# A change to a kernel

A Trainium2 kernel in raw Bass for eight cores. Each change is traced through the code before it is run; then its result is given, and at the end why.

## The inputs

From the reference program:

~~~python
kernel_name = 'mk_seq_preln_d1_jaxref_1024_af4056'
def setup_inputs(seed: int = 0):
    np.random.seed(seed)
    _w = jnp.asarray
    def _L0_attn_setup():
        import jax, jax.numpy as jnp
        import numpy as np
        import math
        HIDDEN = 1024
        HEADS = 16
        HEAD = HIDDEN // HEADS
        B, N = (2, 2048)
        NEG_INF = -10000.0
        key = jax.random.key(seed)
        k1, k2, k3, k4, k5 = jax.random.split(key, 5)
        s = 1.0 / math.sqrt(HIDDEN)
        return {'encodings': jax.random.normal(k1, (B, N, HIDDEN), dtype=jnp.float32), 'attn_w': jax.random.uniform(k2, (3 * HIDDEN, HIDDEN), minval=-s, maxval=s, dtype=jnp.float32), 'attn_b': jax.random.uniform(k3, (3 * HIDDEN,), minval=-s, maxval=s, dtype=jnp.float32), 'out_w': jax.random.uniform(k4, (HIDDEN, HIDDEN), minval=-s, maxval=s, dtype=jnp.float32), 'out_b': jax.random.uniform(k5, (HIDDEN,), minval=-s, maxval=s, dtype=jnp.float32)}
    _L0_attn_in = _L0_attn_setup()
    def _L0_ffn_setup():
        import jax, jax.numpy as jnp
        import numpy as np
        D_MODEL = 1024
        M = 64
        INNER = 16
        key = jax.random.key(seed)
        ks = jax.random.split(key, 9)
        def init(k, shape, fan_in):
            bound = 1.0 / np.sqrt(fan_in)
            return jax.random.uniform(k, shape, jnp.float32, -bound, bound)
        x = jax.random.normal(ks[0], (16, 4096, D_MODEL), dtype=jnp.float32)
        Win = init(ks[1], (D_MODEL, M), D_MODEL)
        bin_ = init(ks[2], (M,), D_MODEL)
        W1 = init(ks[3], (M, INNER), 1)
        b1 = init(ks[4], (M, INNER), 1)
        W2 = init(ks[5], (M, INNER), INNER)
        b2 = init(ks[6], (M,), INNER)
        Wout = init(ks[7], (M, D_MODEL), M)
        bout = init(ks[8], (D_MODEL,), M)
        return {'x': x, 'Win': Win, 'bin_': bin_, 'W1': W1, 'b1': b1, 'W2': W2, 'b2': b2, 'Wout': Wout, 'bout': bout}
    _L0_ffn_in = _L0_ffn_setup()
    _d = {
        "L0_attn_encodings": _L0_attn_in["encodings"],
        "L0_attn_attn_w": _L0_attn_in["attn_w"],
        "L0_attn_attn_b": _L0_attn_in["attn_b"],
        "L0_attn_out_w": _L0_attn_in["out_w"],
        "L0_attn_out_b": _L0_attn_in["out_b"],
        "L0_ffn_Win": _L0_ffn_in["Win"],
        "L0_ffn_bin_": _L0_ffn_in["bin_"],
        "L0_ffn_W1": _L0_ffn_in["W1"],
        "L0_ffn_b1": _L0_ffn_in["b1"],
        "L0_ffn_W2": _L0_ffn_in["W2"],
        "L0_ffn_b2": _L0_ffn_in["b2"],
        "L0_ffn_Wout": _L0_ffn_in["Wout"],
        "L0_ffn_bout": _L0_ffn_in["bout"],
    }
    _x0 = _d["L0_attn_encodings"]
    _d["L0_attn_encodings"] = jax.random.normal(jax.random.fold_in(jax.random.key(seed), 1), (32, 2048, 1024), dtype=_x0.dtype)
    del _x0
    return _d
~~~

## The kernel

This version passes the check below. Parts that the changes do not touch are left out, as marked.

~~~python
import numpy as np
import ml_dtypes
import concourse.bass as bass
import concourse.mybir as mybir
from concourse.bass_utils import run_bass_kernel_spmd
from contextlib import ExitStack
from collections import namedtuple
F32 = mybir.dt.float32
BF16 = mybir.dt.bfloat16
AF = mybir.ActivationFunctionType
ALU = mybir.AluOpType
NSEQ = 4
T = 2048
D = 1024
NH = 16
NP = 8
NG = 4
QB = 512
Step = namedtuple("Step", "kind i a b c0 c1")
PSF_KINDS = ("QK", "V", "OP", "SC", "FC", "WO", "BR")
def rounds_of(i):
    nkt = 4 * (i % NG + 1)
    return [(i, h, k0, k0 == 0, k0 + 4 == nkt) for h in range(NH) for k0 in range(0, nkt, 4)]
def slot_place(diag, j):
    if not diag:
        return (0, 0, 512), (512, 0, 512)
    return ((0, 0, 512), (512, 128, 384)) if j == 0 else ((256, 256, 256), (512, 384, 128))
def tokens(i, nst):
    epi, nx = i - 1, i + 1
    has_n, has_e = nx < nst, 0 <= epi < nst
    C, H = [], []
    def chain(kind, st, a=0, b=0, side=()):
        C.append((kind, st, a, b, 0, list(side)))
    def after(n, *side):
        C[min(n, len(C) - 1)][5].extend(side)
    if i == 0:
        for u in (1, 2, 3):
            for k in range(2):
                chain("QK", 0, u, k)
        for t in range(4):
            chain("V", 0, t, 1)
        for u in (4, 5, 6, 7):
            for k in range(2):
                chain("QK", 0, u, k)
        lead = len(C)
    elif i < nst:
        for t in range(4):
            chain("V", i, t, 1)
        for k in range(2):
            chain("QK", i, 7, k)
        lead = len(C)
    else:
        lead = 0
    op0 = len(C)
    if has_e:
        for t in range(4):
            for r in range(2):
                chain("OP", epi, t, r)
    if has_n:
        for u in range(3):
            for k in range(2):
                chain("QK", nx, u, k)
    if has_n:
        for t in range(2):
            chain("V", nx, t, 0)
    sc = len(C)
    if has_e:
        chain("SC", epi)
    if has_n:
        for t in range(2, 4):
            chain("V", nx, t, 0)
        for k in range(2):
            chain("QK", nx, 3, k)
    if has_e:
        chain("FC", epi)
        for t in range(4):
            for r in range(2):
                H.append(("WO", epi, t, r, len(C) + (t if has_n else 0), []))
    if has_n:
        for u in range(4, 7):
            for k in range(2):
                chain("QK", nx, u, k)
    if i == 0:
        for r in range(2):
            chain("BR", 0, r, 0)
    def first_half(st, at):
        after(at, ("LS", st, 0, 0), ("LS", st, 0, 1))
        after(at + 2, ("LR", st, 0, 0))
        after(at + 3, ("LN", st, 0, 0), ("LX", st, 2, 0))
        after(at + 4, ("LN", st, 0, 1), ("LX", st, 3, 0))
    if has_n:
# ... lines 92 to 98 left out
        for t in (2, 3):
            after(lead + 2 if has_e else lead - 1, ("LN", nx, 0, t), ("T1", nx, t, 0))
        if nx + 1 < nst:
            after(lead + 5, ("LX", nx + 1, 0, 0), ("LX", nx + 1, 1, 0))
            first_half(nx + 1, len(C) - 6)
    if has_e:
        for t in range(4):
            after((1, 2, lead, lead + 1)[t] if has_n else 0, ("LXR", epi, t, 0))
            for h in range(2):
                after(max(lead - 1, 0) + 2 * t + h if has_n else 0, ("XB", epi, t, h))
            after(op0 + 2 * t + 1, ("LS", epi, 1, t))
        after(op0 + 5, ("LR", epi, 1, 0))
        after(op0 + 6, ("LN", epi, 1, 0), ("T2", epi, 0, 0), ("LN", epi, 1, 1), ("T2", epi, 1, 0))
        after(min(op0 + 9, sc - 1), ("LR", epi, 1, 1))
        after(min(op0 + 10, sc - 1), ("LN", epi, 1, 2), ("T2", epi, 2, 0), ("LN", epi, 1, 3), ("T2", epi, 3, 0))
        for j in range(8):
            after(sc + (j // 2 if has_n else 0), ("RE", epi, j, 0))
    return C, H
PART = 2
MM_US = 0.216
SLOTS = (2, 2, 2, 2)
EVEN = (1, 1, 0.5, 0.5)
def round_us(r):
    even = EVEN[r[0] % NG]
    if r[4]:
        return 0.576, 10 * 0.029, 1.20 + even * 0.642
    return 0.688, 16 * 0.029, 1.842
def plan(nst):
    out = []
    def add(kind, i, a=0, b=0, c0=0, c1=8):
        out.append(Step(kind, i, a, b, c0, c1))
    def put(tok, c0=0, c1=8):
        kind, st, a, b, _, side = tok
        add(kind, st, a, b, c0, c1)
        if c1 == 8:
            for k in side:
                add(*k)
# ... lines 136 to 153 left out
    for i in range(nst + 1):
        C, H = tokens(i, nst)
# ... lines 156 to 161 left out
        def take_short():
            nonlocal nh, spent
            if nh < len(H) and H[nh][4] <= nc_:
                put(H[nh])
                nh += 1
                spent += MM_US
                return True
            return False
        def take_part():
            nonlocal nc_, at, spent
            if nc_ >= len(C):
                return False
            put(C[nc_], at, at + PART)
            spent += PART * MM_US
            at += PART
            if at == 8:
                nc_, at = nc_ + 1, 0
            return True
# ... lines 180 to 204 left out
class Waiter:
    def __init__(self, engine):
        self.engine = engine
        self.seen = {}
    def wait_ge(self, sem, value):
        if value > self.seen.get(sem.num, 0):
            self.engine.wait_ge(sem, value)
            self.seen[sem.num] = value
def build_program(nseq=NSEQ):
    nc = bass.Bass(target_bir_lowering=False, dynamic_dma_scratch_size=2048)
    def din(name, shape, dt=F32):
        return nc.dram_tensor(name, shape, dt, kind="ExternalInput").ap()
    x_h = din("x", [nseq, T, D])
    out_h = nc.dram_tensor("out", [nseq, T, D], F32, kind="ExternalOutput").ap()
    wqk_h = din("wqk_p", [NP, 128, 2048])
    wv_h = din("wv_r", [2, 128, 4096])
    ow_h = din("ow_r", [2, 128, 4096])
    bqk_h = din("bqk", [128, 16])
    bv_h = din("bv_t", [128, 8])
    ob_h = din("ob_row", [1, D])
    win_h = din("win2", [D, 128])
# ... lines 226 to 229 left out
    fmat_h = din("fmat", [D, 64])
    wout_h = din("wout_aug", [65, D])
    tril_h = din("tril", [128, 128], BF16)
    nst = nseq * NG
    steps = plan(nst)
    rounds = [r for i in range(nst) for r in rounds_of(i)]
    with ExitStack() as st:
        def sb(name, shape, dt):
            return st.enter_context(nc.sbuf_tensor(name, shape, dt))
        s_wqk = sb("s_wqk", [128, NP * 2048], BF16)
        s_wv = sb("s_wv", [128, 2 * 4096], BF16)
        s_ow = sb("s_ow", [128, 2 * 4096], BF16)
        s_win = sb("s_win", [128, 8 * 128], BF16)
        s_fmat = sb("s_fmat", [128, 8 * 64], BF16)
        s_wout = sb("s_wout", [65, 1024], BF16)
        s_k = sb("s_k", [128, NP * T], BF16)
        s_v = sb("s_v", [128, 16 * NH * 65], BF16)
        s_q = sb("s_q", [128, NP * QB], BF16)
        s_qx = sb("s_qx", [128, NP * QB], BF16)
        s_kst = [sb(f"s_kst{k}", [128, QB], BF16) for k in range(2)]
        s_xlnT = sb("s_xlnT", [128, 8 * QB], BF16)
        s_ct = [sb(f"s_ct{i}", [128, 8 * QB], BF16) for i in range(2)]
        s_probs = [sb(f"s_probs{i}", [128, 1024], BF16) for i in range(4)]
        s_xl = [sb(f"s_xl{i}", [128, 1024], F32) for i in range(2)]
        s_xr = [sb(f"s_xr{i}", [128, 1024], F32) for i in range(4)]
        s_xln = [[sb(f"s_xln{i}{k}", [128, 1024], BF16) for k in range(2)] for i in range(2)]
        s_combn = [sb(f"s_combn{k}", [128, 512], BF16) for k in range(2)]
        s_g = sb("s_g", [65, 512], BF16)
        s_s = s_xln[1][1][:, :].bitcast(F32)
        s_ob = sb("s_ob", [128, 1024], BF16)
        s_tril = sb("s_tril", [128, 128], BF16)
        s_bqk = sb("s_bqk", [128, 16], F32)
        s_w1 = sb("s_w1", [128, 8], F32)
        s_b1 = sb("s_b1", [128, 8], F32)
        s_bin = sb("s_bin", [128, 1], F32)
        s_b2 = sb("s_b2", [64, 1], F32)
        s_eps = sb("s_eps", [128, 1], F32)
        s_st = [sb(f"s_st{i}", [128, 48], F32) for i in range(2)]
        s_mv = [sb(f"s_mv{i}", [128, 8], F32) for i in range(2)]
        s_rs = [sb(f"s_rs{i}", [128, 4], F32) for i in range(2)]
        s_rc = [sb(f"s_rc{k}", [128, 4], F32) for k in range(2)]
        psS = st.enter_context(nc.psum_tensor("psS", [128, 3072], F32))
        psO = st.enter_context(nc.psum_tensor("psO", [128, 512], F32))
        psF0 = st.enter_context(nc.psum_tensor("psF", [128, 512], F32))
        psF = [psF0[:, :], psS[:, 2048:2560], psS[:, 2560:3072]]
        ones = s_xr[0][:, 512:1024].bitcast(BF16)
        bvb = s_xr[0][:, :].bitcast(BF16)
        obr = s_xr[1][:, :].bitcast(BF16)
        bank, nth, ended, used = {}, {}, [-3, -2, -1], [0, 0, 0]
        slot, after_exp, after_chain, chain_exp = {}, {}, {}, {}
        slot_used, slot_exp = [-3, -2, -1], [0, 0, 0]
        third, open_ = False, set()
        for pos, s in enumerate(steps):
            if s.kind == "S":
                third = SLOTS[s.i % NG] == 3
                for j in range(2):
                    ring = [k for k in range(3) if k < 2 or (third and not open_ & {1, 2})]
                    k = min(ring, key=lambda r: slot_used[r])
                    slot[s.a, j], after_exp[s.a, j] = k, slot_exp[k]
                    after_chain[s.a, j] = used[1:] if k == 2 else (0, 0)
                    slot_used[k], slot_exp[k] = 2 * pos + j, 2 * s.a + j + 1
            elif s.kind in PSF_KINDS:
                key = s[:4]
                if s.c0 == 0:
                    f = min([b for b in range(1 if third else 3) if b not in open_], key=lambda b: ended[b])
                    bank[key], nth[key] = f, used[f]
                    chain_exp[key] = slot_exp[2] if f else 0
                    used[f] += 1
                    open_.add(f)
                if s.c1 == 8:
                    ended[bank[key]] = pos
                    open_.discard(bank[key])
        masks_before, m_ = [], 0
        for r in rounds:
            masks_before.append(m_)
            m_ += 2 if r[4] else 0
        def on_act(s):
            return s.kind in ("QK", "V") and s.i % NG in (1, 2) and s.i > 0
        def sem(name):
            return st.enter_context(nc.semaphore(name))
        full = [sem(f"psF{f}_full") for f in range(3)]
        free = [sem(f"psF{f}_free") for f in range(3)]
        scored, expd, masked = sem("scored"), sem("expd"), sem("masked")
        attended, recipd, normed = sem("attended"), sem("recipd"), sem("normed")
        stat = [sem(f"stat{k}") for k in range(2)]
        mean = [sem(f"mean{k}") for k in range(2)]
        lnd = [sem(f"lnvar{k}") for k in range(2)]
        rstd = [sem(f"rstd{k}") for k in range(2)]
        xlnd = [sem(f"xln{k}") for k in range(2)]
        relud, biased = sem("relud"), sem("biased")
        xt_in = [sem(f"xlnT_from{k}") for k in range(2)]
        x2t_in = [sem(f"x2lnT_from{k}") for k in range(2)]
        ct_in = [sem(f"ct_from{k}") for k in range(2)]
        q_in = [sem(f"q_from{k}") for k in range(2)]
        k_in = [sem(f"k_from{k}") for k in range(2)]
        consts, init = sem("consts_in"), sem("init_done")
        ld_xl = [sem(f"xl{t}_in") for t in range(2)]
        ld_xr = [sem(f"xr{t}_in") for t in range(4)]
        stored = [sem(f"out{t}_stored") for t in range(4)]
        ld_wqk = [sem(f"wqk{u}_in") for u in range(NP)]
        ld_wv = [sem(f"wv{r}_in") for r in range(2)]
        ld_ow = [sem(f"ow{r}_in") for r in range(2)]
        ld_ffn, ld_row = sem("ffn_in"), sem("bias_rows_in")
        blk = st.enter_context(nc.Block())
        def tok0(i):
            return divmod(i, NG)[0], divmod(i, NG)[1] * QB
        def token_cols(buf, t):
            return buf[:, :].rearrange("p (c t) -> p c t", c=8)[:, :, t * 128:(t + 1) * 128]
        def psum_ready(w, key):
            w.wait_ge(full[bank[key]], nth[key] + 1)
        def out_of_psum(w, key):
            w.wait_ge(free[bank[key]], nth[key] + 1)
        def x_source(i, t):
            return (s_xr[t], ld_xr[t], 16) if i == 0 and t >= 2 else (
                s_xl[t % 2], ld_xl[t % 2], 16 * (1 if i == 0 else 2 * i + t // 2))
        def sync(e):
            w = Waiter(e)
            for s in steps:
# ... lines 348 to 356 left out
                elif s.kind == "LXR":
# ... lines 358 to 365 left out
                    sq, o = tok0(i)
                    e.dma_start(s_xr[t][:, :], x_h[sq, o + t * 128:o + (t + 1) * 128, :]).then_inc(ld_xr[t], 16)
                elif s.kind == "T1":
                    w.wait_ge(xlnd[0], 4 * i + t + 1)
                    if i:
                        for q in range(4):
                            psum_ready(w, ("V", i - 1, q, 1))
                        for k in range(2):
                            psum_ready(w, ("QK", i - 1, 7, k))
                    e.dma_start_transpose(token_cols(s_xlnT, t), s_xln[0][t % 2][:, :]).then_inc(xt_in[t % 2], 16)
                elif s.kind == "T2":
                    w.wait_ge(xlnd[1], 4 * i + t + 1)
                    for r in range(2):
                        psum_ready(w, ("OP", i, t, r))
                    e.dma_start_transpose(token_cols(s_ct[i % 2], t),
                                          s_xln[1][t % 2][:, :]).then_inc(x2t_in[t % 2], 16)
                elif s.kind == "CT":
                    unit = i * NP + t
# ... lines 384 to 389 left out
                elif s.kind == "QK" and s.c1 == 8:
                    u = s.a
                    out_of_psum(w, s[:4])
                    if s.b:
                        src = s_kst[u % 2][:, :].rearrange("p (m e t) -> p m e t", m=2, e=2)
                        o = u * T + (i % NG) * QB
                        dst = s_k[:, o:o + QB].rearrange("p (m h t) -> p m h t", m=2, h=2)
                        for hd in range(2):
                            for par in range(2):
                                e.dma_start(dst[64 * par:64 * par + 64, :, hd, :],
                                            src[64 * hd:64 * hd + 64, :, par, :]).then_inc(k_in[u % 2], 16)
                    else:
                        c = slice(u * QB, (u + 1) * QB)
                        e.dma_start(s_qx[0:64, c], s_q[64:128, c]).then_inc(q_in[u % 2], 16)
                        e.dma_start(s_qx[64:128, c], s_q[0:64, c]).then_inc(q_in[u % 2], 16)
                elif s.kind == "WO" and s.b == 1:
                    out_of_psum(w, ("WO", i, t, 0))
                    out_of_psum(w, ("WO", i, t, 1))
                    sq, o = tok0(i)
                    e.dma_start(out_h[sq, o + t * 128:o + (t + 1) * 128, :], s_xr[t][:, :]).then_inc(stored[t], 16)
            for t in range(4):
                w.wait_ge(stored[t], 16 * nst)
        def tensor(e):
            w = Waiter(e)
            def chain(s, f, lhs, rhs, rows=128):
                for c in range(s.c0, s.c1):
                    mm = e.matmul(psF[f][0:rows, :], lhs(c), rhs(c), start=c == 0, stop=c == 7,
                                  skip_group_check=True)
                    if c == 7:
                        mm.then_inc(full[f], 1)
            for s in steps:
                i, a, b = s.i, s.a, s.b
                if s.kind in PSF_KINDS:
                    key = s[:4]
                    f = bank[key]
                    if s.c0 == 0:
                        if nth[key]:
                            w.wait_ge(free[f], nth[key])
                        if chain_exp[key]:
                            w.wait_ge(expd, chain_exp[key])
                if s.kind == "S":
                    _, h, k0, _, diag = rounds[a]
                    u, hd = divmod(h, 2)
                    w.wait_ge(q_in[u % 2], 32 * (4 * i + u // 2 + 1))
                    w.wait_ge(k_in[u % 2], 64 * (4 * i + u // 2 + 1))
                    for j in range(2):
                        if after_exp[a, j]:
                            w.wait_ge(expd, after_exp[a, j])
                        for k in range(2):
                            if after_chain[a, j][k]:
                                w.wait_ge(free[k + 1], after_chain[a, j][k])
                        ko = u * T + (k0 + 2 * j + hd) * 128
                        for half in range(2):
                            col, q0, nq = slot_place(diag, j)[half]
# ... lines 444 to 446 left out
                            mm = e.matmul(psS[:, o:o + nq], s_k[lo:lo + 64, ko:ko + 128],
                                          q[lo:lo + 64, u * QB + q0:u * QB + q0 + nq],
                                          start=True, stop=True, skip_group_check=True)
                        mm.then_inc(scored, 1)
                elif s.kind == "A":
                    _, h, k0, first, last = rounds[a]
                    head = i * NH + h
                    if first:
                        w.wait_ge(init, 1)
                        if head:
                            w.wait_ge(normed, head)
                        for t in range(4):
                            out_of_psum(w, ("V", i, t, h // 8))
                    for j in range(2):
# ... lines 461 to 464 left out
                        P = s_probs[(a % 2) * 2 + j]
                        for half in range(2):
                            kt = k0 + 2 * j + half
                            col, q0, _ = slot_place(last, j)[half]
                            for t in range(q0 // 128, 4):
                                o = col + t * 128 - q0
                                mm = e.matmul(psO[:, t * 65:(t + 1) * 65], P[:, o:o + 128],
                                              s_v[:, (kt * NH + h) * 65:(kt * NH + h + 1) * 65],
                                              start=first and j == 0 and half == 0 and t == 0,
                                              stop=last and j == 1 and half == 1, skip_group_check=True)
                    mm.then_inc(attended, 1)
                elif s.kind == "QK":
                    if i == 0 and s.c0 == 0:
                        w.wait_ge(ld_wqk[a], 16)
                    for k in range(2):
                        w.wait_ge(xt_in[k], 32 * (i + 1))
                    o = a * 2048 + b * 128
                    chain(s, f, lambda c: s_wqk[:, o + c * 256:o + c * 256 + 128],
                          lambda c: s_xlnT[:, c * QB:(c + 1) * QB])
                elif s.kind == "V":
                    if i == 0 and s.c0 == 0:
                        w.wait_ge(ld_wv[b], 16)
                    w.wait_ge(xt_in[a % 2], 32 * i + 16 * (a // 2 + 1))
                    chain(s, f, lambda c: s_xlnT[:, c * QB + a * 128:c * QB + (a + 1) * 128],
                          lambda c: s_wv[:, b * 4096 + c * 512:b * 4096 + (c + 1) * 512])
                elif s.kind == "OP":
                    for k in range(2):
                        w.wait_ge(ct_in[k], 64 * (i + 1))
                    ct = s_ct[i % 2]
                    chain(s, f, lambda c: ct[:, c * QB + a * 128:c * QB + (a + 1) * 128],
                          lambda c: s_ow[:, b * 4096 + c * 512:b * 4096 + (c + 1) * 512])
                elif s.kind == "SC":
                    for k in range(2):
                        w.wait_ge(x2t_in[k], 32 * (i + 1))
                    w.wait_ge(ld_ffn, 48)
                    ct = s_ct[i % 2]
                    chain(s, f, lambda c: s_win[:, c * 128:(c + 1) * 128],
                          lambda c: ct[:, c * QB:(c + 1) * QB])
                elif s.kind == "FC":
                    w.wait_ge(relud, 8 * (i + 1))
                    ct = s_ct[i % 2]
                    chain(s, f, lambda c: s_fmat[:, c * 64:(c + 1) * 64],
                          lambda c: ct[:, c * QB:(c + 1) * QB], rows=64)
                elif s.kind == "WO":
                    out_of_psum(w, ("FC", i, 0, 0))
                    e.matmul(psF[f], s_g[0:65, a * 128:(a + 1) * 128], s_wout[0:65, b * 512:(b + 1) * 512],
                             start=True, stop=True, skip_group_check=True).then_inc(full[f], 1)
                elif s.kind == "BR":
                    w.wait_ge(ld_ow[a], 16)
                    w.wait_ge(ld_row, 32)
                    w.wait_ge(init, 1)
                    for c in range(s.c0, s.c1):
                        e.matmul(psF[f], bvb[:, c:c + 1].broadcast_to([128, 128]),
                                 s_ow[:, a * 4096 + c * 512:a * 4096 + (c + 1) * 512],
                                 start=c == 0, stop=False, skip_group_check=True)
                    if s.c1 == 8:
                        e.matmul(psF[f], ones[0:1, 0:128], obr[0:1, a * 512:(a + 1) * 512],
                                 start=False, stop=True, skip_group_check=True).then_inc(full[f], 1)
        def evacuate(e, w, s):
            i, a, b = s.i, s.a, s.b
            key = s[:4]
            f = bank[key]
            act = on_act(s)
            if s.kind == "QK":
                dst = s_kst[a % 2][:, :] if b else s_q[:, a * QB:(a + 1) * QB]
                if b and 4 * i + a // 2:
                    w.wait_ge(k_in[a % 2], 64 * (4 * i + a // 2))
                bias = s_bqk[:, a + 8 * b:a + 8 * b + 1]
                w.wait_ge(consts, 16 * 6)
                psum_ready(w, key)
                if act:
                    e.activation(dst, psF[f], AF.Identity, bias=bias).then_inc(free[f], 1)
                else:
                    e.tensor_scalar(dst, psF[f], bias, None, ALU.add).then_inc(free[f], 1)
                return
            tt = (i % NG) * 4 + a
            dst = s_v[:, (tt * NH + 8 * b) * 65:(tt * NH + 8 * b + 8) * 65].rearrange(
                "p (h l) -> p h l", l=65)[:, :, 0:64]
            src = psF[f].rearrange("p (h l) -> p h l", l=64)
            psum_ready(w, key)
            if act:
                e.copy(dst, src).then_inc(free[f], 1)
            else:
                e.tensor_copy(dst, src).then_inc(free[f], 1)
        def vector(e):
            w = Waiter(e)
            e.memset(s_eps[:, :], 1e-5)
            e.memset(s_g[64:65, :], 1.0)
            e.memset(ones[0:1, 0:128], 1.0)
            e.memset(s_v[:, :].rearrange("p (t l) -> p t l", l=65)[:, :, 64:65], 1.0).then_inc(init, 1)
            nstat = [0, 0]
            for s in steps:
# ... lines 557 to 573 left out
                elif s.kind == "LS":
# ... lines 575 to 579 left out
                    for h in range(2):
                        if a:
                            out_of_psum(w, ("OP", i, b, h))
                        e.bn_stats(s_st[a][:, b * 12 + h * 6:b * 12 + h * 6 + 6],
                                   src[:, h * 512:(h + 1) * 512]).then_inc(stat[a], 1)
                        nstat[a] += 1
                    w.wait_ge(stat[a], nstat[a])
                    e.bn_aggr(s_mv[a][:, b * 2:b * 2 + 2], s_st[a][:, b * 12:b * 12 + 12]).then_inc(mean[a], 1)
                elif s.kind == "LN":
# ... lines 589 to 591 left out
                    if a and i:
                        w.wait_ge(relud, 8 * i)
                    if i or b >= 2:
                        w.wait_ge(done, 32 * i + 16 * (b // 2))
# ... lines 596 to 603 left out
                elif s.kind in ("QK", "V"):
                    if not on_act(s):
                        evacuate(e, w, s)
                elif s.kind == "OP" or s.kind == "WO":
                    xr = s_xr[a][:, b * 512:(b + 1) * 512]
                    w.wait_ge(biased, 8 * i + 2 * a + b + 1)
                    psum_ready(w, key)
                    e.tensor_tensor(xr, psF[bank[key]], xr, ALU.add).then_inc(free[bank[key]], 1)
                elif s.kind == "SC":
                    if i:
                        w.wait_ge(relud, 8 * i)
                    w.wait_ge(consts, 16 * 6)
                    psum_ready(w, key)
                    e.tensor_scalar(s_s, psF[bank[key]], s_bin[:, 0:1], None,
                                    ALU.add).then_inc(free[bank[key]], 1)
                elif s.kind == "FC":
                    if i:
                        psum_ready(w, ("WO", i - 1, 3, 1))
                        psum_ready(w, ("WO", i - 1, 3, 0))
                    psum_ready(w, key)
                    e.tensor_scalar(s_g[0:64, :], psF[bank[key]][0:64, :], s_b2[:, 0:1], None,
                                    ALU.add).then_inc(free[bank[key]], 1)
                elif s.kind == "BR":
                    psum_ready(w, key)
                    e.tensor_copy(s_ob[:, a * 512:(a + 1) * 512],
                                  psF[bank[key]]).then_inc(free[bank[key]], 1)
        def scalar(e):
            w = Waiter(e)
            for dst, src in ((s_tril, tril_h), (s_bqk, bqk_h), (s_w1, w1_h), (s_b1, b1_h), (s_bin, bin_h),
                             (s_b2, b2_h)):
                e.dma_start(dst[:, :], src).then_inc(consts, 16)
            for s in steps:
                i, a, b = s.i, s.a, s.b
                if s.kind == "S":
                    diag = rounds[a][4]
                    for j in range(2):
                        c0, c1 = (0, 1024) if not diag else (0, 896) if j == 0 else (256, 640)
                        if a >= 2:
                            w.wait_ge(attended, a - 1)
                        w.wait_ge(scored, 2 * a + j + 1)
                        o = slot[a, j] * 1024
                        e.activation(s_probs[(a % 2) * 2 + j][:, c0:c1], psS[:, o + c0:o + c1], AF.Exp, bias=0.0,
                                     scale=0.125).then_inc(expd, 1)
                elif s.kind == "LR":
                    w.wait_ge(init, 1)
                    w.wait_ge(mean[a], 4 * i + 2 * b + 2)
                    var = s_mv[a][:, b * 4:b * 4 + 4].rearrange("p (j k) -> p j k", k=2)[:, :, 1:2]
                    rs = s_rs[a][:, 2 * b:2 * b + 2]
                    e.activation(rs.unsqueeze(2), var, AF.Ln, bias=s_eps[:, 0:1]).then_inc(lnd[a], 1)
                    w.wait_ge(lnd[a], 2 * i + b + 1)
                    e.activation(rs, rs, AF.Exp, scale=-0.5).then_inc(rstd[a], 1)
                elif s.kind == "RE":
                    out_of_psum(w, ("SC", i, 0, 0))
                    w.wait_ge(consts, 16 * 6)
                    e.activation(s_ct[i % 2][:, a * QB:(a + 1) * QB], s_s, AF.Relu,
                                 bias=s_b1[:, a:a + 1], scale=s_w1[:, a:a + 1]).then_inc(relud, 1)
                elif s.kind in ("QK", "V") and s.c1 == 8 and on_act(s):
                    evacuate(e, w, s)
        def gpsimd(e):
            w = Waiter(e)
            def wqk(u):
                e.dma_start(s_wqk[:, u * 2048:(u + 1) * 2048], wqk_h[u]).then_inc(ld_wqk[u], 16)
            def wv(r):
                e.dma_start(s_wv[:, r * 4096:(r + 1) * 4096], wv_h[r]).then_inc(ld_wv[r], 16)
            wqk(0)
            wv(0)
            for k in range(2):
                w.wait_ge(xt_in[k], 32)
            for u in range(1, 4):
                wqk(u)
            wv(1)
            for u in range(4, 8):
                wqk(u)
            for r in range(2):
                e.dma_start(s_ow[:, r * 4096:(r + 1) * 4096], ow_h[r]).then_inc(ld_ow[r], 16)
            e.dma_start(s_win[:, :].rearrange("p (c f) -> p c f", c=8),
                        win_h.rearrange("(c p) f -> p c f", c=8)).then_inc(ld_ffn, 16)
            e.dma_start(s_fmat[:, :].rearrange("p (c f) -> p c f", c=8),
                        fmat_h.rearrange("(c p) f -> p c f", c=8)).then_inc(ld_ffn, 16)
            e.dma_start(s_wout[:, :], wout_h).then_inc(ld_ffn, 16)
            e.dma_start(bvb[:, 0:8], bv_h).then_inc(ld_row, 16)
            e.dma_start(obr[0:1, 0:1024], ob_h).then_inc(ld_row, 16)
            w.wait_ge(consts, 16 * 6)
            for s in steps:
                i, a, b = s.i, s.a, s.b
                if s.kind == "S":
                    if not rounds[a][4]:
                        continue
                    for j in range(2):
                        c0, step = (0, 512) if j == 0 else (256, 256)
                        dg = s_probs[(a % 2) * 2 + j][:, c0:c0 + 2 * step].rearrange(
                            "p (h c) -> p h c", h=2)[:, :, 0:128]
                        tri = s_tril[:, :].unsqueeze(1).broadcast_to([128, 2, 128])
                        w.wait_ge(expd, 2 * a + j + 1)
                        e.tensor_tensor(dg, dg, tri, ALU.mult).then_inc(masked, 1)
                elif s.kind == "XB":
                    for r in range(2):
                        out_of_psum(w, ("BR", 0, r, 0))
                    w.wait_ge(ld_xr[a], 16 * (i + 1 + (a >= 2)))
                    c = slice(b * 512, (b + 1) * 512)
                    e.tensor_tensor(s_xr[a][:, c], s_xr[a][:, c], s_ob[:, c], ALU.add).then_inc(biased, 1)
        blk.sync(sync)
# ... lines 706 to 731 left out
    def by_half(w):
        return np.ascontiguousarray(
            w.reshape(8, 128, 2, 512).transpose(2, 1, 0, 3).reshape(2, 128, 4096))
    bqk = np.ascontiguousarray(
        np.concatenate([ab[q_rows].reshape(8, 128), ab[k_rows].reshape(8, 128)], axis=0).T)
    def halves(w):
        return np.ascontiguousarray(
            np.concatenate([w[:, 0::2], w[:, 1::2]], axis=0).astype(np.float32))
# ... lines 740 to 742 left out
        for par in range(2):
# ... lines 744 to 758 left out
def kernel(**inputs):
    x = np.asarray(inputs["L0_attn_encodings"])
    shared = prep_inputs(inputs)
    nc = build_program(NSEQ)
    in_maps = []
    for core in range(8):
        m = dict(shared)
        m["x"] = np.ascontiguousarray(x[core * NSEQ:(core + 1) * NSEQ])
        in_maps.append(m)
    res = run_bass_kernel_spmd(nc, in_maps, core_ids=list(range(8)))
    return np.concatenate([r["out"] for r in res.results], axis=0)
~~~

## The check

Each version is built for the chip and then run in the instruction-level simulator with its race detector on. The run must end, and the outputs must be finite and agree with the reference within bounds. A version can fail by a data race, a semaphore race, a deadlock, NaN or inf, wrong values, a read of memory that it has not written, or a refusal by the build. The simulator fills memory that was never written with NaN and refuses most reads of bytes that still belong to an earlier tile.

## Change 1, to the kernel above

~~~diff
--- before.py
+++ after.py
@@ -34,12 +34,12 @@
     def after(n, *side):
         C[min(n, len(C) - 1)][5].extend(side)
     if i == 0:
-        for u in (1, 2, 3):
+        for u in (1, 2, 3, 4):
             for k in range(2):
                 chain("QK", 0, u, k)
         for t in range(4):
             chain("V", 0, t, 1)
-        for u in (4, 5, 6, 7):
+        for u in (5, 6, 7):
             for k in range(2):
                 chain("QK", 0, u, k)
         lead = len(C)
@@ -56,22 +56,32 @@
         for t in range(4):
             for r in range(2):
                 chain("OP", epi, t, r)
+    if i == 0:
+        for t in range(4):
+            chain("V", nx, t, 0)
     if has_n:
         for u in range(3):
             for k in range(2):
                 chain("QK", nx, u, k)
-    if has_n:
+    if has_n and has_e:
         for t in range(2):
             chain("V", nx, t, 0)
     sc = len(C)
-    if has_e:
+    if i == nst:
+        for g in range(2):
+            chain("SC", epi, g)
+            chain("FC", epi, g)
+            for t in (2 * g, 2 * g + 1):
+                for r in range(2):
+                    H.append(("WO", epi, t, r, len(C), []))
+    elif has_e:
         chain("SC", epi)
     if has_n:
-        for t in range(2, 4):
+        for t in range(2 if has_e else 4, 4):
             chain("V", nx, t, 0)
         for k in range(2):
             chain("QK", nx, 3, k)
-    if has_e:
+    if has_e and i < nst:
         chain("FC", epi)
         for t in range(4):
             for r in range(2):
@@ -107,6 +117,15 @@
             for h in range(2):
                 after(max(lead - 1, 0) + 2 * t + h if has_n else 0, ("XB", epi, t, h))
             after(op0 + 2 * t + 1, ("LS", epi, 1, t))
+    if i == nst:
+        for t in (1, 3):
+            after(op0 + 2 * t + 1, ("LR", epi, 1, t // 2))
+            for q in (t - 1, t):
+                after(op0 + 2 * t + 1, ("LN", epi, 1, q), ("T2", epi, q, 0))
+        for g in range(2):
+            for j in range(8):
+                after(sc + 2 * g, ("RE", epi, j, g))
+    elif has_e:
         after(op0 + 5, ("LR", epi, 1, 0))
         after(op0 + 6, ("LN", epi, 1, 0), ("T2", epi, 0, 0), ("LN", epi, 1, 1), ("T2", epi, 1, 0))
         after(min(op0 + 9, sc - 1), ("LR", epi, 1, 1))
@@ -264,6 +283,7 @@
         s_bin = sb("s_bin", [128, 1], F32)
         s_b2 = sb("s_b2", [64, 1], F32)
         s_eps = sb("s_eps", [128, 1], F32)
+        s_warm = sb("s_warm", [128, 1], F32)
         s_st = [sb(f"s_st{i}", [128, 48], F32) for i in range(2)]
         s_mv = [sb(f"s_mv{i}", [128, 8], F32) for i in range(2)]
         s_rs = [sb(f"s_rs{i}", [128, 4], F32) for i in range(2)]
@@ -290,6 +310,8 @@
                     slot_used[k], slot_exp[k] = 2 * pos + j, 2 * s.a + j + 1
             elif s.kind in PSF_KINDS:
                 key = s[:4]
+                if s.kind in ("OP", "SC", "FC", "WO") and s.i == nst - 1:
+                    third = False
                 if s.c0 == 0:
                     f = min([b for b in range(1 if third else 3) if b not in open_], key=lambda b: ended[b])
                     bank[key], nth[key] = f, used[f]
@@ -320,8 +342,8 @@
         xt_in = [sem(f"xlnT_from{k}") for k in range(2)]
         x2t_in = [sem(f"x2lnT_from{k}") for k in range(2)]
         ct_in = [sem(f"ct_from{k}") for k in range(2)]
-        q_in = [sem(f"q_from{k}") for k in range(2)]
-        k_in = [sem(f"k_from{k}") for k in range(2)]
+        q_in = [sem(f"q{u}_in") for u in range(NP)]
+        k_in = [sem(f"k{u}_in") for u in range(NP)]
         consts, init = sem("consts_in"), sem("init_done")
         ld_xl = [sem(f"xl{t}_in") for t in range(2)]
         ld_xr = [sem(f"xr{t}_in") for t in range(4)]
@@ -331,6 +353,13 @@
         ld_ow = [sem(f"ow{r}_in") for r in range(2)]
         ld_ffn, ld_row = sem("ffn_in"), sem("bias_rows_in")
         blk = st.enter_context(nc.Block())
+        def passes(i):
+            return 2 if i == nst - 1 else 1
+        def pass_tokens(i, g):
+            n = QB // passes(i)
+            return slice(g * n, (g + 1) * n)
+        def relus(i, g):
+            return 8 * (i + g + 1)
         def tok0(i):
             return divmod(i, NG)[0], divmod(i, NG)[1] * QB
         def token_cols(buf, t):
@@ -397,11 +426,11 @@
                         for hd in range(2):
                             for par in range(2):
                                 e.dma_start(dst[64 * par:64 * par + 64, :, hd, :],
-                                            src[64 * hd:64 * hd + 64, :, par, :]).then_inc(k_in[u % 2], 16)
+                                            src[64 * hd:64 * hd + 64, :, par, :]).then_inc(k_in[u], 16)
                     else:
                         c = slice(u * QB, (u + 1) * QB)
-                        e.dma_start(s_qx[0:64, c], s_q[64:128, c]).then_inc(q_in[u % 2], 16)
-                        e.dma_start(s_qx[64:128, c], s_q[0:64, c]).then_inc(q_in[u % 2], 16)
+                        e.dma_start(s_qx[0:64, c], s_q[64:128, c]).then_inc(q_in[u], 16)
+                        e.dma_start(s_qx[64:128, c], s_q[0:64, c]).then_inc(q_in[u], 16)
                 elif s.kind == "WO" and s.b == 1:
                     out_of_psum(w, ("WO", i, t, 0))
                     out_of_psum(w, ("WO", i, t, 1))
@@ -413,7 +442,8 @@
             w = Waiter(e)
             def chain(s, f, lhs, rhs, rows=128):
                 for c in range(s.c0, s.c1):
-                    mm = e.matmul(psF[f][0:rows, :], lhs(c), rhs(c), start=c == 0, stop=c == 7,
+                    mv = rhs(c)
+                    mm = e.matmul(psF[f][0:rows, 0:mv.shape[-1]], lhs(c), mv, start=c == 0, stop=c == 7,
                                   skip_group_check=True)
                     if c == 7:
                         mm.then_inc(full[f], 1)
@@ -430,8 +460,8 @@
                 if s.kind == "S":
                     _, h, k0, _, diag = rounds[a]
                     u, hd = divmod(h, 2)
-                    w.wait_ge(q_in[u % 2], 32 * (4 * i + u // 2 + 1))
-                    w.wait_ge(k_in[u % 2], 64 * (4 * i + u // 2 + 1))
+                    w.wait_ge(q_in[u], 32 * (i + 1))
+                    w.wait_ge(k_in[u], 64 * (i + 1))
                     for j in range(2):
                         if after_exp[a, j]:
                             w.wait_ge(expd, after_exp[a, j])
@@ -483,7 +513,7 @@
                           lambda c: s_xlnT[:, c * QB:(c + 1) * QB])
                 elif s.kind == "V":
                     if i == 0 and s.c0 == 0:
-                        w.wait_ge(ld_wv[b], 16)
+                        w.wait_ge(ld_wv[b], 32)
                     w.wait_ge(xt_in[a % 2], 32 * i + 16 * (a // 2 + 1))
                     chain(s, f, lambda c: s_xlnT[:, c * QB + a * 128:c * QB + (a + 1) * 128],
                           lambda c: s_wv[:, b * 4096 + c * 512:b * 4096 + (c + 1) * 512])
@@ -495,22 +525,20 @@
                           lambda c: s_ow[:, b * 4096 + c * 512:b * 4096 + (c + 1) * 512])
                 elif s.kind == "SC":
                     for k in range(2):
-                        w.wait_ge(x2t_in[k], 32 * (i + 1))
+                        w.wait_ge(x2t_in[k], 32 * i + (32 if passes(i) == 1 else 16 * (a + 1)))
                     w.wait_ge(ld_ffn, 48)
-                    ct = s_ct[i % 2]
-                    chain(s, f, lambda c: s_win[:, c * 128:(c + 1) * 128],
-                          lambda c: ct[:, c * QB:(c + 1) * QB])
+                    ct = s_ct[i % 2][:, :].rearrange("p (c t) -> p c t", c=8)[:, :, pass_tokens(i, a)]
+                    chain(s, f, lambda c: s_win[:, c * 128:(c + 1) * 128], lambda c: ct[:, c, :])
                 elif s.kind == "FC":
-                    w.wait_ge(relud, 8 * (i + 1))
-                    ct = s_ct[i % 2]
-                    chain(s, f, lambda c: s_fmat[:, c * 64:(c + 1) * 64],
-                          lambda c: ct[:, c * QB:(c + 1) * QB], rows=64)
+                    w.wait_ge(relud, relus(i, a))
+                    ct = s_ct[i % 2][:, :].rearrange("p (c t) -> p c t", c=8)[:, :, pass_tokens(i, a)]
+                    chain(s, f, lambda c: s_fmat[:, c * 64:(c + 1) * 64], lambda c: ct[:, c, :], rows=64)
                 elif s.kind == "WO":
-                    out_of_psum(w, ("FC", i, 0, 0))
+                    out_of_psum(w, ("FC", i, a * passes(i) // 4, 0))
                     e.matmul(psF[f], s_g[0:65, a * 128:(a + 1) * 128], s_wout[0:65, b * 512:(b + 1) * 512],
                              start=True, stop=True, skip_group_check=True).then_inc(full[f], 1)
                 elif s.kind == "BR":
-                    w.wait_ge(ld_ow[a], 16)
+                    w.wait_ge(ld_ow[a], 32)
                     w.wait_ge(ld_row, 32)
                     w.wait_ge(init, 1)
                     for c in range(s.c0, s.c1):
@@ -527,8 +555,8 @@
             act = on_act(s)
             if s.kind == "QK":
                 dst = s_kst[a % 2][:, :] if b else s_q[:, a * QB:(a + 1) * QB]
-                if b and 4 * i + a // 2:
-                    w.wait_ge(k_in[a % 2], 64 * (4 * i + a // 2))
+                if b and (i or a >= 2):
+                    w.wait_ge(k_in[(a - 2) % NP], 64 * (i if a < 2 else i + 1))
                 bias = s_bqk[:, a + 8 * b:a + 8 * b + 1]
                 w.wait_ge(consts, 16 * 6)
                 psum_ready(w, key)
@@ -614,14 +642,16 @@
                         w.wait_ge(relud, 8 * i)
                     w.wait_ge(consts, 16 * 6)
                     psum_ready(w, key)
-                    e.tensor_scalar(s_s, psF[bank[key]], s_bin[:, 0:1], None,
+                    tk = pass_tokens(i, a)
+                    e.tensor_scalar(s_s[:, tk], psF[bank[key]][:, 0:tk.stop - tk.start], s_bin[:, 0:1], None,
                                     ALU.add).then_inc(free[bank[key]], 1)
                 elif s.kind == "FC":
-                    if i:
+                    if i and a == 0:
                         psum_ready(w, ("WO", i - 1, 3, 1))
                         psum_ready(w, ("WO", i - 1, 3, 0))
                     psum_ready(w, key)
-                    e.tensor_scalar(s_g[0:64, :], psF[bank[key]][0:64, :], s_b2[:, 0:1], None,
+                    tk = pass_tokens(i, a)
+                    e.tensor_scalar(s_g[0:64, tk], psF[bank[key]][0:64, 0:tk.stop - tk.start], s_b2[:, 0:1], None,
                                     ALU.add).then_inc(free[bank[key]], 1)
                 elif s.kind == "BR":
                     psum_ready(w, key)
@@ -632,6 +662,8 @@
             for dst, src in ((s_tril, tril_h), (s_bqk, bqk_h), (s_w1, w1_h), (s_b1, b1_h), (s_bin, bin_h),
                              (s_b2, b2_h)):
                 e.dma_start(dst[:, :], src).then_inc(consts, 16)
+            w.wait_ge(init, 1)
+            e.activation(s_warm[:, :], s_eps[:, 0:1], AF.Exp)
             for s in steps:
                 i, a, b = s.i, s.a, s.b
                 if s.kind == "S":
@@ -653,9 +685,10 @@
                     w.wait_ge(lnd[a], 2 * i + b + 1)
                     e.activation(rs, rs, AF.Exp, scale=-0.5).then_inc(rstd[a], 1)
                 elif s.kind == "RE":
-                    out_of_psum(w, ("SC", i, 0, 0))
+                    out_of_psum(w, ("SC", i, b, 0))
                     w.wait_ge(consts, 16 * 6)
-                    e.activation(s_ct[i % 2][:, a * QB:(a + 1) * QB], s_s, AF.Relu,
+                    tk = pass_tokens(i, b)
+                    e.activation(s_ct[i % 2][:, a * QB + tk.start:a * QB + tk.stop], s_s[:, tk], AF.Relu,
                                  bias=s_b1[:, a:a + 1], scale=s_w1[:, a:a + 1]).then_inc(relud, 1)
                 elif s.kind in ("QK", "V") and s.c1 == 8 and on_act(s):
                     evacuate(e, w, s)
@@ -663,26 +696,40 @@
             w = Waiter(e)
             def wqk(u):
                 e.dma_start(s_wqk[:, u * 2048:(u + 1) * 2048], wqk_h[u]).then_inc(ld_wqk[u], 16)
-            def wv(r):
-                e.dma_start(s_wv[:, r * 4096:(r + 1) * 4096], wv_h[r]).then_inc(ld_wv[r], 16)
+            def wv_part(r, k):
+                c = slice(r * 4096 + k * 2048, r * 4096 + (k + 1) * 2048)
+                e.dma_start(s_wv[:, c], wv_h[r][:, k * 2048:(k + 1) * 2048]).then_inc(ld_wv[r], 16)
+            def ow_part(r, k):
+                c = slice(r * 4096 + k * 2048, r * 4096 + (k + 1) * 2048)
+                e.dma_start(s_ow[:, c], ow_h[r][:, k * 2048:(k + 1) * 2048]).then_inc(ld_ow[r], 16)
+            def late_weights(h):
+                if h < 2:
+                    wqk(3 + h)
+                elif h < 4:
+                    wv_part(1, h - 2)
+                elif h < 7:
+                    wqk(h + 1)
+                elif h < 11:
+                    ow_part((h - 7) // 2, (h - 7) % 2)
+                elif h == 11:
+                    e.dma_start(bvb[:, 0:8], bv_h).then_inc(ld_row, 16)
+                    e.dma_start(obr[0:1, 0:1024], ob_h).then_inc(ld_row, 16)
+                    e.dma_start(s_win[:, :].rearrange("p (c f) -> p c f", c=8),
+                                win_h.rearrange("(c p) f -> p c f", c=8)).then_inc(ld_ffn, 16)
+                elif h == 12:
+                    e.dma_start(s_fmat[:, :].rearrange("p (c f) -> p c f", c=8),
+                                fmat_h.rearrange("(c p) f -> p c f", c=8)).then_inc(ld_ffn, 16)
+                    e.dma_start(s_wout[:, :], wout_h).then_inc(ld_ffn, 16)
+            w.wait_ge(ld_xr[2], 16)
             wqk(0)
-            wv(0)
             for k in range(2):
                 w.wait_ge(xt_in[k], 32)
-            for u in range(1, 4):
-                wqk(u)
-            wv(1)
-            for u in range(4, 8):
-                wqk(u)
-            for r in range(2):
-                e.dma_start(s_ow[:, r * 4096:(r + 1) * 4096], ow_h[r]).then_inc(ld_ow[r], 16)
-            e.dma_start(s_win[:, :].rearrange("p (c f) -> p c f", c=8),
-                        win_h.rearrange("(c p) f -> p c f", c=8)).then_inc(ld_ffn, 16)
-            e.dma_start(s_fmat[:, :].rearrange("p (c f) -> p c f", c=8),
-                        fmat_h.rearrange("(c p) f -> p c f", c=8)).then_inc(ld_ffn, 16)
-            e.dma_start(s_wout[:, :], wout_h).then_inc(ld_ffn, 16)
-            e.dma_start(bvb[:, 0:8], bv_h).then_inc(ld_row, 16)
-            e.dma_start(obr[0:1, 0:1024], ob_h).then_inc(ld_row, 16)
+            wv_part(0, 0)
+            wv_part(0, 1)
+            w.wait_ge(k_in[0], 64)
+            w.wait_ge(q_in[0], 32)
+            wqk(1)
+            wqk(2)
             w.wait_ge(consts, 16 * 6)
             for s in steps:
                 i, a, b = s.i, s.a, s.b
@@ -696,6 +743,8 @@
                         tri = s_tril[:, :].unsqueeze(1).broadcast_to([128, 2, 128])
                         w.wait_ge(expd, 2 * a + j + 1)
                         e.tensor_tensor(dg, dg, tri, ALU.mult).then_inc(masked, 1)
+                    if i == 0:
+                        late_weights(rounds[a][1])
                 elif s.kind == "XB":
                     for r in range(2):
                         out_of_psum(w, ("BR", 0, r, 0))
~~~

### Trace

1. Hunks in order.
- `tokens`, i=0: QK unit 4 moves ahead of the four V(0,t,1) chains, and the V(1,t,0) chains move ahead of QK(1,u).
- `tokens`, i=nst: SC and FC become two passes g=0,1, with WO tokens after each. LR, LN and T2 are regrouped after OP chains op0+3 and op0+7. RE carries its pass in `b`.
- `s_warm`: a new [128,1] F32 tile. `third = False` for the tail.
- `q_in`/`k_in`: eight semaphores each instead of two, with waits in S and in `evacuate`.
- `passes`, `pass_tokens`, `relus`: helpers. The SC, FC, WO and RE operands become token slices.
- `ld_wv` and `ld_ow` waits go to 32 because loads are split. `s_warm` gets an Exp on scalar.
- gpsimd: weight loads wait on `ld_xr[2]`, `k_in[0]` and `q_in[0]`. The rest are issued by `late_weights(h)` inside stage-0 S steps.

2. Chain counts at i=0. The lead is 8 (QK 1-4) + 4 V + 6 (QK 5-7) = 18, as before. Then come 4 V(1,t,0), 6 QK, an empty `range(4, 4)`, 2 QK for unit 3, 6 QK and 2 BR. Each token appears once, and V(1,0..3,0) is complete. At i=nst, C is eight OP, then SC0, FC0, SC1, FC1, so `sc + 2 * g` lands RE on SC0 and SC1.

3. Per-unit semaphores. Each k unit gets four DMAs, so 64 per stage; each q unit gets two, so 32. S waits `32 * (i + 1)` and `64 * (i + 1)` on its own unit. `s_kst[a % 2]` was last used by unit a-2. For a=0, i=3 the code waits `k_in[6] >= 192`, which is three stages of unit 6. For a=5, i=0 it waits `k_in[3] >= 64`. Both are full counts, as the Trainium skill's DMA page requires before data counts as landed. This closes.

4. Does the delayed weight loading lock up?
- `wqk(0)` waits only for an x load. `wv_part(0, ·)` waits for T1. `wqk(1)` waits for unit 0's QK and its exchange, which need only `wqk(0)` and xlnT.
- `wqk(3)` follows round 0's masks and `wqk(4)` round 1's. `wv_part(1, ·)` follows heads 2 and 3, `wqk(5..7)` heads 4-6, and the `ow` parts heads 7-10. The bias rows come at head 11, before BR at the end of C.
- Tensor would block only if a chain were placed before the S of the head that releases it. Chains are paced by `plan`, whose body is partly left out; with 38 chains over 16 rounds no printed line shows such a placement.
- The doubled `ld_wv` and `ld_ow` counts match two loads each.

5. New operands. `s_warm` is written by scalar from `s_eps` after `wait_ge(init, 1)`. `init` is raised by vector's last memset, the same order `LR` relies on, and no one reads `s_warm`. `SLOTS` is all 2, so `third` is already false and the new assignment changes nothing. The chain output `psF[f][0:rows, 0:256]` fits one bank, and start to stop covers the same columns.

6. Counts in the split tail, with nst=16 and i=15. Pass 0 needs `relus` = 8*16 = 128, which is eight RE on top of 120; pass 1 needs 136. Scalar runs pass 0's eight RE before pass 1's. WO with a=0,1 waits FC 0 and a=2,3 waits FC 1 by `a * passes(i) // 4`. FC1 writes `s_g[0:64, 256:512]` while WO(0) and WO(1) read columns 0-255, which are disjoint.

7. Does pass 0's RE overwrite `s_ct` tokens still to be read? It writes tokens 0-255 of each chunk after `out_of_psum` of SC0. SC1 reads tokens 256-511, and T2(2), T2(3) write those. The ranges are disjoint, so this closes.

8. Now the SC waits. The old line was `w.wait_ge(x2t_in[k], 32 * (i + 1))`. The new one, for i=15 and a=0, is 32*15+16 = 496 on both semaphores, against 512 before. T2 tile t increments `x2t_in[t % 2]`. So 496 on `x2t_in[1]` means tile 1 has been transposed and tile 3 has not necessarily been. For SC0's moving operand (tokens 0-255) that is enough.

9. Did the old 512 guard something else as well? `s_s = s_xln[1][1][:, :].bitcast(F32)`: the SC output shares bytes with the LN buffer of odd tiles. T2(3) reads `s_xln[1][t % 2]` = `s_xln[1][1]`, all 1024 bf16, 2048 bytes per partition. Pass 0's evacuation writes `s_s[:, 0:256]`, bytes 0-1023 of those. Before the change, SC's matmul waited for tile 3's transpose, so the evacuation, which waits on SC's `full`, came after that read.

10. What orders them now?
- Vector's list at the tail has LN2, LN3 (sides of OP chain op0+7), then SC0. LN3 fills `s_xln[1][1]` and raises `xlnd[1]` to 64; sync then issues T2(3).
- Vector goes on to SC0 and waits `relud >= 120`, `consts >= 96` and `psum_ready` of SC0. The first two are old events.
- The third comes from tensor, which waited for `x2t_in` at 496, the bank's `free` and `ld_ffn`. None follows T2(3)'s completion.
- LN3's own wait, `32 * i + 16 * (b // 2)` = 496, concerns T2(1).
- T2(3) comes after LN3 on sync, and before SC0's evacuation only `x2t_in[1]` reaching 512 marks its end. T2(2) is issued before T2(3), so its increment cannot stand in.
- LN's hidden lines run before T2(3) can start, so they cannot supply the order either.

11. Timing. After LN3, T2(3) still has to be issued and pay roughly two microseconds of fixed cost. SC0 can start on tensor once OP(3,1) is done, as tiles 0 and 1 were transposed four OP chains earlier, and its eight matmuls of 256 columns take about a microsecond. The write can land while the DMA reads. If it did, token tile 3 would be transposed from overwritten bytes, and values would be wrong too; the unordered pair exists on any schedule.

12. Other aliases. Pass 1's write `s_s[:, 256:512]` follows SC1, which waits 512, so that half is ordered. `bvb` and `obr` in `s_xr[0]` and `s_xr[1]` are loaded at head 11 and read by BR after `ld_row >= 32`; the ordering of LXR against BR is in left-out lines.

13. Weighing. The printed lines show one certain fault: vector's pass-0 SC write into `s_xln[1][1]` against the transpose DMA of tile 3 reading it, in the last stage of each core. Deadlock from the paced weights is only possible through hidden pacing. The forecast is a data race, reported at the tail.

Verdict before the run: it fails with a data race (chance of passing: 4 in 100).

### Result

The version failed with a data race.

~~~text
RaceCondition: Single-core race (core 0)
WRITE(s_xln11) without proper synchronization with prior op WRITE(s_xln11) which is DVE instruction #1627, but this WRITE is only synchronized with DVE instructions through #1624.
Prior Instruction I-28604 : DVE TensorScalarPtr out=[dt.bfloat16@s_xln11_set:[[1024, 128], [1, 512]]] in=[dt.float32@s_xr3_set:[[1024, 128], [1, 512]], dt.float32@s_mv1_set+6:[[8, 128], [1, 1]], dt.float32@s_rs1_set+3:[[4, 128], [1, 1]]] op0=AluOpType.subtract reverse0=False op1=AluOpType.mult reverse1=False apply_transpose=False is_tensor_scalar_addr=False is_scalar_tensor_tensor=False is_tensor_tensor_scan=False negate_second_output=False 
Current Instruction I-28607 : DVE TensorScalarPtr out=[dt.float32@s_xln11_set:[[512, 128], [1, 256]]] in=[dt.float32@psS_set+2048:[[3072, 128], [1, 256]], dt.float32@s_bin_set:[[1, 128], [1, 1]]] op0=AluOpType.add reverse0=False op1=AluOpType.bypass reverse1=False apply_transpose=False is_tensor_scalar_addr=False is_scalar_tensor_tensor=False is_tensor_tensor_scan=False negate_second_output=False  update:S[psF1_free]++1
~~~

## Trying a fix

Steps 9 and 10 found it. I-28607 is pass 0's SC evacuation, 256 fp32 columns of `s_xln11`; I-28604, DVE #1627, is tile 3's `LN` write of the same bytes. The evacuation follows only #1624. It must wait for `x2t_in[1]` at 512, covering that write and T2(3)'s read, while SC0's matmuls keep their early start.

~~~diff
--- before.py
+++ after.py
@@ -644,4 +644,5 @@
                     psum_ready(w, key)
                     tk = pass_tokens(i, a)
+                    w.wait_ge(x2t_in[1], 32 * (i + 1))
                     e.tensor_scalar(s_s[:, tk], psF[bank[key]][:, 0:tk.stop - tk.start], s_bin[:, 0:1], None,
                                     ALU.add).then_inc(free[bank[key]], 1)
~~~

T2(3) waits for tile 3's `xlnd[1]`, and its completion brings `x2t_in[1]` to 32 * 16 = 512, so the new wait orders both the write and the read of `s_xln[1][1]`. T2(3) needs only earlier LN and OP work, so no cycle appears; in other stages tensor already waited for this count. The split tail's `s_g`, `s_ct` and `relud` use looks disjoint or counted. A later fault in left-out tail lines remains the main risk. Chance of passing: 90 in 100.

The patched version passed the check.

The run confirms that `w.wait_ge(x2t_in[1], 32 * (i + 1))` on vector removes the reported race and hides no second fault that the check finds; the patched version was not run on a chip. It cures the fault: the write now follows T2(3)'s completion. SC0's early matmuls stay, but pass 0's evacuation, RE and FC can no longer overlap T2(3).

## Why change 1 failed

A write by vector may follow another access of its bytes only through a wait that covers that access's completion, directly or through another engine's wait, or, for vector's own earlier access, through an explicit drain; the message applies this to two writes of one engine. Before the change, tensor's 512 carried both orders to vector. On a chip, by the Trainium skill's DMA page, the full count shows that T2(3) has finished reading. The runs do not show whether the two vector writes alone would do harm.

The trace in hindsight. The forecast was right. Steps 8 to 10 decided it and hold. Two side remarks are false without touching the verdict. Step 1 says that WO's operands become token slices, but the diff changes only WO's wait. Step 4 says that unit 0's QK and exchange need only `wqk(0)` and xlnT, but the QK evacuation also waits for `consts`.

The trace named T2(3)'s read against SC0's write; the message names LN3's write against it. Both come from the same missing wait, but step 10 did not test the vector pair.

Step 4 rested on left-out pacing and step 12 on left-out LXR lines. The patched version keeps both, so the check found no deadlock or race there. Step 11's overlap was an estimate, not run.

To carry over. When a chain is split and its wait lowered to the part it reads, list every buffer its output aliases and check whether the old full wait also ordered the earlier write and DMA read of those bytes.
